# A change to a kernel

A Trainium2 kernel in Tile for eight cores. Each change is traced through the code before it is run; then its result is given, and at the end why.

## The inputs

From the reference program:

~~~python
kernel_name = 'mk_adj_preln_d2_adj_64_eb52b3'
_drawn_inputs = setup_float32
def setup_float32(seed: int = 0):
    np.random.seed(seed)
    _w = jnp.asarray
    def _rec_inputs():
        import jax
        import jax.numpy as jnp
        _gk = jax.random.key(0)
        x = -0.006082 + 1.001 * jax.random.normal(jax.random.fold_in(_gk, 1), (128, 128, 64), jnp.float32)
        _a = jax.random.bernoulli(jax.random.fold_in(_gk, 2), 0.0625, (128, 128, 128))
        _a = jnp.logical_or(_a, jnp.swapaxes(_a, -1, -2))
        _a = jnp.logical_or(_a, jnp.eye(128, dtype=bool))
        _af = _a.astype(jnp.float32)
        _af = _af * jax.random.uniform(jax.random.fold_in(_gk, 3), (128, 128, 128), jnp.float32, 0.05, 4.42607)
        adj = _af
        return x, adj
    x, adj = _rec_inputs()
    def _L0_gnn_setup():
        import jax, jax.numpy as jnp
        import numpy as np
        key = jax.random.key(0)
        ks = jax.random.split(key, 6)
        B, N, F, H, O = (2, 512, 64, 192, 64)
        x = jax.random.normal(ks[0], (B, N, F), dtype=jnp.float32)
        adj = jax.random.normal(ks[1], (B, N, N), dtype=jnp.float32)
        W1 = jax.random.normal(ks[2], (2 * F, H), dtype=jnp.float32) * (1.0 / np.sqrt(2 * F))
        b1 = jax.random.normal(ks[3], (H,), dtype=jnp.float32) * 0.02
        W2 = jax.random.normal(ks[4], (H, O), dtype=jnp.float32) * (1.0 / np.sqrt(H))
        b2 = jax.random.normal(ks[5], (O,), dtype=jnp.float32) * 0.02
        return {'x': x, 'adj': adj, 'W1': W1, 'b1': b1, 'W2': W2, 'b2': b2}
    _L0_gnn_all = _L0_gnn_setup()
    _L0_gnn_in = {k: v for k, v in _L0_gnn_all.items() if k in ('W1', 'b1', 'W2', 'b2', )}
    del _L0_gnn_all
    def _L1_gnn_setup():
        import jax, jax.numpy as jnp
        import numpy as np
        B, N, F_IN, F_OUT = (32, 2048, 64, 64)
        key = jax.random.key(0)
        k1, k2, k3 = jax.random.split(key, 3)
        vertices = jax.random.normal(k1, (B, N, F_IN), dtype=jnp.float32)
        g_mat = jax.random.uniform(k2, (B, N, N), dtype=jnp.float32)
        W = jax.random.normal(k3, (F_OUT, F_IN), dtype=jnp.float32) * (1.0 / np.sqrt(F_IN))
        return {'vertices': vertices, 'g_mat': g_mat, 'W': W}
    _L1_gnn_all = _L1_gnn_setup()
    _L1_gnn_in = {k: v for k, v in _L1_gnn_all.items() if k in ('W', )}
    del _L1_gnn_all
    return {
        "x": x,
        "adj": adj,
        "L0_gnn_W1": _L0_gnn_in["W1"],
        "L0_gnn_b1": _L0_gnn_in["b1"],
        "L0_gnn_W2": _L0_gnn_in["W2"],
        "L0_gnn_b2": _L0_gnn_in["b2"],
        "L1_gnn_W": _L1_gnn_in["W"],
    }
def setup_float32(seed=0):
    import zlib
    import numpy as np
    out = dict(_drawn_inputs(seed))
    spreads = {}
    factors = {}
    for name, (base, spread) in spreads.items():
        noise = np.random.default_rng([zlib.crc32(name.encode()), seed]).standard_normal(out[name].shape)
        drawn = base * np.exp(spread * noise) if base else spread * noise
        out[name] = jnp.asarray(drawn.astype(out[name].dtype))
    for name, factor in factors.items():
        out[name] = (out[name] * factor).astype(out[name].dtype)
    return out
def setup_inputs():
    return {k: jnp.asarray(v).astype(jnp.bfloat16) for k, v in setup_float32(0).items()}
~~~

## The kernel

This version passes the check below.

~~~python
from contextlib import ExitStack
import concourse.bass as bass
from concourse import mybir
from concourse.masks import make_identity, make_upper_triangular
BF = mybir.dt.bfloat16
F32 = mybir.dt.float32
ALU = mybir.AluOpType
ACTF = mybir.ActivationFunctionType
ENG = mybir.EngineType
NG = 16
NP = 8
F = 64
H = 192
T0 = 19
EB = 128
NON = 512.0
GROUPS = [[0], [1, 2], [3, 4], [5, 6], [7]]
SLOTG = [[0], [1, 2], [3, 4], [5, 6, 7]]
POOLT = ()
LAG = 3
FBP = 3
XH = T0 // 2
CHUNKS = ["A0", "B0", "A1", "B1", "XA", "XB", "L"]
def input_shard_spec():
    s = ("core_a", "core_b", "hbm")
    return {"x": (s, None, None), "adj": (s, None, None)}
def kernel(tc, ins, outs):
    nc = tc.nc
    x, adj, out = ins["x"], ins["adj"], outs[0]
    w1, b1, w2, b2, wl1 = (ins[k] for k in ("L0_gnn_W1", "L0_gnn_b1", "L0_gnn_W2", "L0_gnn_b2", "L1_gnn_W"))
    mm = nc.tensor.matmul
    kw = dict(skip_group_check=True)
    act = nc.scalar.activation
    dve, pool = nc.vector, nc.gpsimd
    with ExitStack() as es:
        cst = es.enter_context(tc.sbuf_pool(name="cst", bufs=1))
        wk = es.enter_context(tc.sbuf_pool(name="wk", bufs=2))
        wk3 = es.enter_context(tc.sbuf_pool(name="wk3", bufs=3))
        ev = es.enter_context(tc.sbuf_pool(name="ev", bufs=4))
        pg = es.enter_context(tc.psum_pool(name="pg", bufs=2))
        pa = es.enter_context(tc.psum_pool(name="pa", bufs=2))
        pm = es.enter_context(tc.psum_pool(name="pm", bufs=2))
        A = cst.tile([128, NG, 128], BF, name="A")
        X = cst.tile([128, NG, F], BF, name="X")
        W1 = cst.tile([128, 2, H], BF, name="W1")
        W2t = cst.tile([128, F], BF, name="W2t")
        W2bd = cst.tile([128, 128], BF, name="W2bd")
        Wn = cst.tile([128, 128], BF, name="Wn")
        b2r = cst.tile([128, 2, F], BF, name="b2r")
        b2p = cst.tile([128, 2, F], BF, name="b2p")
        b1b = cst.tile([128, 448], BF, name="b1b")
        h2s = [cst.tile([128, 192], BF, name=f"h2_{k}") for k in range(2)]
        b1T = cst.tile([128, 256], BF, name="b1T")
        W2x = cst.tile([128, F], BF, name="W2x")
        RC = cst.tile([128, 448], BF, name="RC")
        RN = cst.tile([128, 448], BF, name="RN")
        LP = cst.tile([128, 512], BF, name="LP")
        b1r = cst.tile([128, H], BF, name="b1r")
        VC = cst.tile([128, 128], BF, name="VC")
        ident = cst.tile([128, 128], BF, name="ident")
        tri = cst.tile([128, 128], BF, name="tri")
        stri = cst.tile([128, 128], BF, name="stri")
        trb = cst.tile([128, 128], BF, name="trb")
        iot = cst.tile([128, EB], F32, name="iot")
        iob = cst.tile([128, EB], F32, name="iob")
        o128 = cst.tile([128, 128], BF, name="o128")
        mhalf = cst.tile([128, NG], F32, name="mhalf")
        m128 = cst.tile([128, 128], BF, name="m128")
        one = cst.tile([128, 1], BF, name="one")
        S1 = cst.tile([128, H], BF, name="S1")
        W1bT = cst.tile([128, 256], BF, name="W1bT")
        WTbd = cst.tile([128, 128], BF, name="WTbd")
        XR = cst.tile([128, NG, F], F32, name="XR")
        adjT = cst.tile([128, NG * 128], BF, name="adjT")
        RK = cst.tile([128, NG * 128], BF, name="RK")
        mk = cst.tile([128, NG * 128], BF, name="mk")
        mvx = cst.tile([128, NG, 2], F32, name="mvx")
        rsx = cst.tile([128, NG], F32, name="rsx")
        mks = cst.tile([128, NG * 128], BF, name="mks")
        ne = cst.tile([128, NG], F32, name="ne")
        offs = cst.tile([128, 2, NG], F32, name="offs")
        offb = cst.tile([128, NG], BF, name="offb")
        E8 = [cst.tile([128, 8, 2, F], BF, name=f"E8_{p}") for p in range(NP)]
        def adj_load(eng, a, b):
            eng.dma_start(out=A[:, a:b, :], in_=adj[a:b].rearrange("g j k -> j g k"))
        def x_load(eng, a, b):
            eng.dma_start(out=X[:, a:b, :], in_=x[a:b].rearrange("g j f -> j g f"))
        def gcols(g, n=1):
            return slice(g * 128, (g + n) * 128)
        def layernorm_stats(xin, n, tag):
            st = wk.tile([128, n, 6], F32, name=f"st{tag}")
            mv = wk.tile([128, n, 2], F32, name=f"mv{tag}")
            for g in range(n):
                dve.bn_stats(out=st[:, g, :], in_=xin[:, g, :])
            for g in range(n):
                dve.bn_aggr(out=mv[:, g, :], in_=st[:, g, :])
            rs = wk.tile([128, n], F32, name=f"rs{tag}")
            pool.tensor_scalar(rs[:], mv[:, :, 1], 1e-5, None, op0=ALU.add)
            pool.tensor_tensor(rs[:], rs[:], mhalf[:, 0:n], op=ALU.pow)
            return mv, rs
        def ranks(grp):
            g0, n = 2 * grp[0], 2 * len(grp)
            c = gcols(g0, n)
            yield "P"
            pt = pm.tile([128, n * 128], BF, name="pt", tag="mp")
            for g in range(n):
                nc.tensor.transpose(pt[:, gcols(g)], A[:, g0 + g, :], ident[:])
            yield "E"
            act(adjT[:, c], pt[:], ACTF.Copy)
            dve.tensor_scalar(mk[:, c], adjT[:, c], 0.0, None, op0=ALU.is_gt)
            yield "P"
            pr = pm.tile([128, n * 128], F32, name="pr", tag="mp")
            mm(pr[:], lhsT=trb[:], rhs=mk[:, c], start=True, stop=True)
            yield "E"
            act(RK[:, c], pr[:], ACTF.Copy, bias=NON)
            dve.tensor_scalar(mks[:, c], RK[:, c], float(T0), None, op0=ALU.is_lt)
        def degrees(g0, n):
            yield "P"
            pd = pm.tile([128, n], F32, name="pd", tag="mp")
            for g in range(n):
                mm(pd[:, g : g + 1], lhsT=mk[:, gcols(g0 + g)], rhs=one[:], start=(g == 0), stop=True, **kw)
            yield "E"
            dve.tensor_scalar(ne[:, g0 : g0 + n], pd[:], float(T0), float(-T0), op0=ALU.min, op1=ALU.add)
            ov = wk.tile([128, n], BF, name="ov")
            dve.tensor_scalar(ov[:], pd[:], float(-T0), 0.0, op0=ALU.add, op1=ALU.max)
            yield "P"
            pf = pm.tile([128, 2, n], F32, name="pf", tag="mp")
            mm(pf[:, 0, :], lhsT=stri[:], rhs=ov[:], start=True, stop=True, **kw)
            mm(pf[:, 1, :], lhsT=tri[:], rhs=ov[:], start=False, stop=True, **kw)
            yield "E"
            act(offs[:, :, g0 : g0 + n], pf[:], ACTF.Copy)
            pool.tensor_copy(offb[:, g0 : g0 + n], offs[:, 0, g0 : g0 + n])
        def overflow_edges(grp, lohi, lob, res, pfx="", RK=RK):
            g0, n = 2 * grp[0], 2 * len(grp)
            pl = cst if pfx else wk
            yield "P"
            pk = pm.tile([128, n * 128], BF, name="pk", tag="mp")
            for g in range(n):
                nc.tensor.transpose(pk[:, gcols(g)], RK[:, gcols(g0 + g)], ident[:])
            yield "E"
            rkN = pl.tile([128, n, 128], BF, name=pfx + "rkN")
            act(rkN[:].rearrange("p g k -> p (g k)"), pk[:], ACTF.Copy)
            jl = pl.tile([128, n, EB], BF, name=pfx + "jl")
            jh = pl.tile([128, n, EB], BF, name=pfx + "jh")
            J = pl.tile([128, n, EB], BF, name=pfx + "J")
            for g in range(n):
                for k, t in ((0, jl), (1, jh)):
                    pool.tensor_scalar(t[:, g, :], iot[:], lohi[:, k, g0 + g : g0 + g + 1], None, op0=ALU.is_ge)
            pool.tensor_tensor(J[:], jl[:], jh[:], op=ALU.subtract)
            yield "E"
            yield "E"
            yield "P"
            pj = pm.tile([128, n * 128], BF, name="pj", tag="mp")
            for g in range(n):
                nc.tensor.transpose(pj[:, gcols(g)], J[:, g, :], ident[:])
            yield "E"
            JT = pl.tile([128, n, 128], BF, name=pfx + "JT")
            act(JT[:].rearrange("p g j -> p (g j)"), pj[:], ACTF.Copy)
            yield "P"
            pq = pm.tile([128, n, EB], F32, name="pq", tag="mp")
            for g in range(n):
                mm(pq[:, g, :], lhsT=rkN[:, g, :], rhs=J[:, g, :], start=(g == 0), stop=False, **kw)
                mm(pq[:, g, :], lhsT=lob[:, g0 + g : g0 + g + 1].broadcast_to([128, 128]), rhs=J[:, g, :], start=False, stop=True, **kw)
            yield "E"
            K = pl.tile([128, n, EB], BF, name=pfx + "K")
            dve.tensor_tensor(K[:], pq[:], iob[:].unsqueeze(1).broadcast_to([128, n, EB]), op=ALU.is_equal)
            for i, p in enumerate(grp):
                res[p] = (J, JT, K, 2 * i)
        def moments(g0, n):
            yield "E"
            st = wk.tile([128, n, 6], F32, name="sta")
            for g in range(0, n, 4):
                if g:
                    yield "E"
                m = min(g + 4, n)
                for u in range(g, m):
                    dve.bn_stats(out=st[:, u, :], in_=X[:, g0 + u, :])
                for u in range(g, m):
                    dve.bn_aggr(out=mvx[:, g0 + u, :], in_=st[:, u, :])
            c = slice(g0, g0 + n)
            pool.tensor_scalar(rsx[:, c], mvx[:, c, 1], 1e-5, None, op0=ALU.add)
            pool.tensor_tensor(rsx[:, c], rsx[:, c], mhalf[:, 0:n], op=ALU.pow)
        def nodes(p, res, pfx="", X=X, mvx=mvx, rsx=rsx):
            pl = cst if pfx else wk3
            yield "E"
            u = slice(2 * p, 2 * p + 2)
            hn = pl.tile([128, 2, F], BF, name=pfx + "hn")
            if p > 0:
                xm = pl.tile([128, 2, F], F32, name="xma")
                pool.tensor_tensor(xm[:], X[:, u, :], mvx[:, u, 0:1].broadcast_to([128, 2, F]), op=ALU.subtract)
                pool.tensor_tensor(hn[:], xm[:], rsx[:, u].unsqueeze(2).broadcast_to([128, 2, F]), op=ALU.mult)
                yield "E"
            else:
                for g in range(2):
                    dve.tensor_scalar(hn[:, g, :], X[:, 2 * p + g, :], mvx[:, 2 * p + g, 0:1], rsx[:, 2 * p + g : 2 * p + g + 1], op0=ALU.subtract, op1=ALU.mult)
            yield "P"
            ph = pm.tile([128, 128], BF, name="ph", tag="mp")
            nc.tensor.transpose(ph[:], hn[:].rearrange("p g f -> p (g f)"), ident[:])
            yield "E"
            hT = pl.tile([128, 128], BF, name=pfx + "hT")
            dve.tensor_scalar(hT[:], ph[:], 0.0, None, op0=ALU.max)
            yield "P"
            pc = pm.tile([128, 448], F32, name="pc", tag="mp")
            mm(pc[:], lhsT=hT[:], rhs=RC[:], start=True, stop=False)
            mm(pc[:], lhsT=m128[:], rhs=b1b[:], start=False, stop=True)
            yield "E"
            C = pl.tile([128, 448], BF, name=pfx + "C")
            act(C[:], pc[:], ACTF.Copy)
            d = res.setdefault(p, {})
            d["C"], d["hT"] = C, hT
            if not pfx:
                yield "P"
                pat = pm.tile([128, 512], F32, name="pat", tag="mp")
                for b in range(4):
                    mm(pat[:, gcols(b)], lhsT=LP[:, gcols(b)], rhs=hT[:], start=True, stop=True, **kw)
                yield "E"
                aT = pl.tile([128, 512], BF, name="aT")
                act(aT[:], pat[:], ACTF.Copy)
                ra = pl.tile([128, 512], BF, name="ra")
                dve.tensor_scalar(ra[:], aT[:], 0.0, None, op0=ALU.max)
                d["aT"], d["ra"] = aT, ra
            yield "P"
            pan = pm.tile([128, 448], F32, name="pan", tag="mp")
            mm(pan[:], lhsT=hT[:], rhs=RN[:], start=True, stop=True)
            yield "E"
            AN = pl.tile([128, 448], BF, name=pfx + "AN")
            act(AN[:], pan[:], ACTF.Copy)
            d["AN"] = AN
        def overflow_add(p, ovf, nd, acc, pfx=""):
            J, JT, K, o = ovf[p]
            C, AN = nd[p]["C"], nd[p]["AN"]
            pl = cst if pfx else wk
            yield "P"
            pe = pm.tile([128, 384], F32, name="pe", tag="mp")
            for g in range(2):
                mm(pe[:, gcols(g)], lhsT=C[:, gcols(g)], rhs=K[:, o + g, :], start=(g == 0), stop=False, **kw)
                mm(pe[:, gcols(g)], lhsT=AN[:, gcols(g)], rhs=J[:, o + g, :], start=False, stop=True, **kw)
            for M, oh in ((C, K), (AN, J)):
                for g in range(2):
                    mm(pe[:, 256:384], lhsT=M[:, 256 + 64 * g : 384 + 64 * g], rhs=oh[:, o + g, :], start=False, stop=(M is AN and g == 1), **kw)
            yield "E"
            RO = pl.tile([128, 384], BF, name=pfx + "RO")
            act(RO[:], pe[:], ACTF.Relu, scale=-1.0)
            yield "P"
            py = pm.tile([128, 256], F32, name="py", tag="mp")
            mm(py[:, 0:64], lhsT=RO[:, 0:128], rhs=W2t[:], start=True, stop=False, **kw)
            mm(py[:, 64:128], lhsT=RO[:, 128:256], rhs=W2t[:], start=False, stop=False, **kw)
            mm(py[:, 0:128], lhsT=RO[:, 256:384], rhs=W2bd[:], start=False, stop=True, **kw)
            if not pfx:
                mm(py[:, 128:256], lhsT=nd[p]["hT"][:], rhs=VC[:], start=False, stop=False, **kw)
                mm(py[:, 128:256], lhsT=o128[:], rhs=b2p[:].rearrange("p a f -> p (a f)"), start=False, stop=True, **kw)
            yield "E"
            Y = pl.tile([128, 128], BF, name=pfx + "Y")
            dve.tensor_tensor(Y[:], py[:, 0:128], b2r[:].rearrange("p a f -> p (a f)"), op=ALU.add)
            if not pfx:
                D = wk.tile([128, 128], BF, name="D")
                act(D[:], py[:, 128:256], ACTF.Copy)
            yield "P"
            if pfx:
                fa = pm.tile([128, 128], F32, name="fa", tag="mp")
                for g in range(2):
                    mm(fa[:, g * F : (g + 1) * F], lhsT=JT[:, o + g, :], rhs=Y[:, g * F : (g + 1) * F], start=(g == 0), stop=True, **kw)
                yield "E"
                dve.tensor_tensor(acc[p], fa[:].rearrange("p (g f) -> p g f", g=2), acc[p], op=ALU.add)
                return
            a, ra = acc[p], nd[p]["ra"]
            for g in range(2):
                o1, o2 = slice(g * F, (g + 1) * F), slice(128 + g * F, 128 + (g + 1) * F)
                mm(a[:, o1], lhsT=JT[:, o + g, :], rhs=Y[:, o1], start=False, stop=False, **kw)
                mm(a[:, o1], lhsT=mks[:, gcols(2 * p + g)], rhs=D[:, o1], start=False, stop=False, **kw)
                mm(a[:, o2], lhsT=ra[:, gcols(2 * g)], rhs=W2t[:], start=False, stop=False, **kw)
                mm(a[:, o2], lhsT=ra[:, gcols(2 * g + 1)], rhs=W2bd[:, 0:64], start=False, stop=True, **kw)
        def run(gen):
            for _ in gen:
                pass
        mx = []
        def fallback_count():
            allo = cst.tile([128, 1], F32, name="allo")
            dve.tensor_reduce(allo[:], offs[:, 1, :], axis=mybir.AxisListType.X, op=ALU.max)
            mxi = cst.tile([128, 1], mybir.dt.int32, name="mxi")
            dve.tensor_copy(mxi[:], allo[:])
            mx.append(mxi)
        def fallback():
            m = nc.values_load(mx[0][127:128, 0:1], min_val=0, max_val=128 * 128)
            with tc.If(m > EB, preferred_fallthrough_block=False):
                lohi = cst.tile([128, 2, 2], F32, name="lohi")
                lob = cst.tile([128, 2], BF, name="lob")
                fX = cst.tile([128, 2, F], BF, name="fX")
                fmv = cst.tile([128, 2, 2], F32, name="fmv")
                frs = cst.tile([128, 2], F32, name="frs")
                fRK = cst.tile([128, 256], BF, name="fRK")
                fS = cst.tile([128, 2, F], F32, name="fS")
                RKg = RK[:].rearrange("p (g j) -> p g j", g=NG)
                with tc.For_i(0, NG, 2) as g:
                    two = bass.ds(g, 2)
                    dve.tensor_copy(lohi[:], offs[:, :, two])
                    dve.tensor_copy(fX[:], X[:, two, :])
                    dve.tensor_copy(fmv[:], mvx[:, two, :])
                    dve.tensor_copy(frs[:], rsx[:, two])
                    dve.tensor_copy(fRK[:].rearrange("p (g j) -> p g j", g=2), RKg[:, two, :])
                    dve.memset(fS[:], 0.0)
                    with tc.For_i(EB, m, EB):
                        dve.tensor_scalar(lohi[:], lohi[:], float(-EB), None, op0=ALU.add)
                        dve.tensor_copy(lob[:], lohi[:, 0, :])
                        fo, fn = {}, {}
                        run(overflow_edges([0], lohi, lob, fo, "f", fRK))
                        run(nodes(0, fn, "f", fX, fmv, frs))
                        run(overflow_add(0, fo, fn, {0: fS[:]}, "f"))
                    dve.tensor_tensor(XR[:, two, :], XR[:, two, :], fS[:], op=ALU.add)
        def base(p, acc):
            a = acc[p]
            yield "E"
            for g in range(2):
                xr = XR[:, 2 * p + g, :]
                dve.scalar_tensor_tensor(xr, a[:, 128 + g * F : 192 + g * F], ne[:, 2 * p + g : 2 * p + g + 1], xr, op0=ALU.mult, op1=ALU.add)
            yield "E"
            xr = XR[:, 2 * p : 2 * p + 2, :]
            dve.tensor_tensor(xr, a[:, 0:128].rearrange("p (g f) -> p g f", g=2), xr, op=ALU.add)
        def tail(p, cc):
            xr = XR[:, 2 * p : 2 * p + 2, :]
            yield "E"
            mv, rs = layernorm_stats(xr, 2, "b")
            xm = wk.tile([128, 2, F], F32, name="xm")
            h2 = h2s[p % 2]
            (dve if p == NP - 1 else pool).tensor_tensor(xm[:], xr, mv[:, :, 0:1].broadcast_to([128, 2, F]), op=ALU.subtract)
            yield "E"
            if p < NP - 1:
                yield "E"
            dve.scalar_tensor_tensor(h2[:].rearrange("p (a f) -> p a f", f=F)[:, 0:3:2, :], xm[:], 0.0, rs[:].unsqueeze(2).broadcast_to([128, 2, F]), op0=ALU.max, op1=ALU.mult)
            yield "P"
            pg2 = pm.tile([128, 128], F32, name="pg2", tag="mp")
            for g in range(2):
                mm(pg2[:], lhsT=h2[:, 64 * g : 64 * g + 128], rhs=adjT[:, gcols(2 * p + g)], start=(g == 0), stop=(g == 1))
            yield "E"
            agT = wk.tile([128, 128], BF, name="agT")
            act(agT[:], pg2[:], ACTF.Copy)
            yield "P"
            po = pm.tile([128, 128], F32, name="po", tag="mp")
            mm(po[:], lhsT=agT[:], rhs=WTbd[:], start=True, stop=True, **kw)
            yield "E"
            y = cst.tile([128, 2, F], BF, name=f"y{p}")
            dve.tensor_tensor(y[:], po[:].rearrange("p (g f) -> p g f", g=2), xr, op=ALU.add)
            cc.remote_dma_broadcast_einops(E8[p][:], y[:], remote_sem=cc.sems[p], repeat="R p g f -> S p R g f")
        G = {}
        gdone = {}
        of_pair = {p: gi for gi, grp in enumerate(GROUPS) for p in grp}
        slotg = {p: gi for gi, grp in enumerate(SLOTG) for p in grp}
        def slot(gi, t):
            grp = SLOTG[gi]
            n = 256 * len(grp)
            if gi not in G:
                G[gi] = wk.tile([128, T0, n], BF, name="G")
            rk = RK[:, 256 * grp[0] : 256 * grp[0] + n]
            (pool if gi and t in POOLT else dve).tensor_scalar(G[gi][:, t, :], rk, float(t), None, op0=ALU.is_equal)
            gdone[gi] = t + 1
        def slots_upto(gi, t):
            for u in range(gdone.get(gi, 0), t):
                slot(gi, u)
        acc, nd, ovf = {}, {}, {}
        def gather(p, ch):
            gi = slotg[p]
            slots_upto(gi, {"0": 8, "1": 16, "A": 2 * XH, "B": 2 * XH, "L": T0}[ch[-1]])
            j0 = 256 * SLOTG[gi].index(p)
            C = nd[p]["C"]
            gp = pg.tile([128, 8, 128], F32, name="gp")
            px = None
            def gsl(g, u, m):
                return G[gi][:, u : u + m, j0 + g * 128 : j0 + (g + 1) * 128]
            def halves(dst, g, u, m):
                cx = C[:, 256 + 128 * g : 320 + 128 * g]
                for k in range(2):
                    mm(dst(k), lhsT=cx, rhs=gsl(g, u + k * XH, m), start=True, stop=True, **kw)
            if ch == "L":
                for g in range(2):
                    mm(gp[:, 4 * g : 4 * g + 3, :], lhsT=C[:, gcols(g)], rhs=gsl(g, 16, 3), start=True, stop=True, **kw)
                for g in range(2):
                    halves(lambda k: gp[64 * k : 64 * k + 64, 4 * g + 3, :], g, 8, 1)
                px = pm.tile([128, 128], F32, name="px", tag="mp")
                for g in range(2):
                    mm(px[64 * g : 64 * g + 64, :], lhsT=C[:, 256 + 128 * g : 320 + 128 * g], rhs=gsl(g, T0 - 1, 1), start=True, stop=True, **kw)
            elif ch[0] == "X":
                for u in (0, 4):
                    halves(lambda k: gp[64 * k : 64 * k + 64, u : u + 4, :], "AB".index(ch[1]), u, 4)
            else:
                g, t0 = "AB".index(ch[0]), 8 * int(ch[1])
                for u in (0, 4):
                    mm(gp[:, u : u + 4, :], lhsT=C[:, gcols(g)], rhs=gsl(g, t0 + u, 4), start=True, stop=True, **kw)
            return gp, px
        def evac(p, ch, gp):
            gp, px = gp
            Et = ev.tile([128, 8, 128], BF, name="E")
            act(Et[:], gp[:], ACTF.Copy)
            Em = None
            if px is not None:
                Em = wk.tile([128, 128], BF, name="Em")
                act(Em[:], px[:], ACTF.Copy)
            return Et, Em
        def slotmax(p, ch, Et):
            Et, Em = Et
            aT = nd[p]["aT"]
            R = ev.tile([128, 8, 128], BF, name="R")
            Rm = None
            if ch == "L":
                for g in range(2):
                    dve.tensor_tensor(R[:, 4 * g : 4 * g + 3, :], Et[:, 4 * g : 4 * g + 3, :], aT[:, gcols(2 * g)].unsqueeze(1).broadcast_to([128, 3, 128]), op=ALU.max)
                dve.tensor_tensor(R[:, 3:8:4, :], Et[:, 3:8:4, :], aT[:].rearrange("p (a j) -> p a j", a=4)[:, 1:4:2, :], op=ALU.max)
                Rm = wk.tile([128, 128], BF, name="Rm")
                for g in range(2):
                    h = slice(64 * g, 64 * g + 64)
                    dve.tensor_tensor(Rm[h, :], Em[h, :], aT[h, gcols(2 * g + 1)], op=ALU.max)
            else:
                b = {"A": 0, "B": 2}.get(ch[0], 1 if ch == "XA" else 3)
                dve.tensor_tensor(R[:], Et[:], aT[:, gcols(b)].unsqueeze(1).broadcast_to([128, 8, 128]), op=ALU.max)
            return R, Rm
        def slotsum(p, ch, R):
            R, Rm = R
            first = p not in acc
            if first:
                acc[p] = pa.tile([128, 512], F32, name="acc")
            a = acc[p]
            for u in range(8):
                if ch == "L":
                    g, w = u // 4, W2x if u % 4 == 3 else W2t
                elif ch[0] == "X":
                    g, w = "AB".index(ch[1]), W2x
                else:
                    g, w = "AB".index(ch[0]), W2t
                mm(a[:, g * F : (g + 1) * F], lhsT=R[:, u, :], rhs=w[:], start=first and u == 0, stop=False, **kw)
            if Rm is not None:
                mm(a[:, 0:128], lhsT=Rm[:], rhs=W2bd[:], start=False, stop=False, **kw)
        order = {ENG.PE, ENG.Activation, ENG.DVE, ENG.Pool}
        with tc.collective(replica_groups=[list(range(8))], shared_outs=[e[:] for e in E8], sems=8) as cc, tc.manual_schedule(engines=order):
            adj_load(nc.sync, 0, 2)
            x_load(nc.sync, 0, 2)
            for d in range(2):
                nc.scalar.dma_start(out=W1[64 * d : 64 * d + 64, :, :], in_=w1[:, :].rearrange("(a f) h -> f a h", a=2))
            make_identity(nc, ident[:])
            make_upper_triangular(nc, tri[:])
            for t in (RC, RN, LP, b1b):
                pool.memset(t[:], 0.0)
            nc.sync.dma_start(out=b1r[:], in_=b1[:].unsqueeze(0).broadcast_to([128, H]))
            nc.scalar.dma_start(out=W2t[:], in_=w2[0:128, :])
            adj_load(nc.sync, 2, 6)
            x_load(nc.sync, 2, 16)
            adj_load(nc.sync, 6, 10)
            adj_load(nc.sync, 10, 16)
            dve.memset(W2bd[:], 0.0)
            dve.memset(Wn[:], 0.0)
            dve.memset(mhalf[:], -0.5)
            dve.memset(m128[:], -1.0 / 128.0)
            dve.memset(o128[:], 1.0 / 128.0)
            dve.memset(one[:], 1.0)
            for t in h2s:
                dve.memset(t[:], 0.0)
            for d in (0, 64):
                pool.dma_start(out=W2bd[d : d + 64, d : d + 64], in_=w2[128:192, :])
                pool.dma_start(out=W2x[d : d + 64, :], in_=w2[128:192, :])
            pool.dma_start(out=b2r[:], in_=b2[:].unsqueeze(0).unsqueeze(0).broadcast_to([128, 2, F]))
            for d in (0, 64):
                pool.dma_start(out=Wn[d : d + 64, d : d + 64], in_=wl1[:, :])
            pool.dma_start(out=XR[:], in_=x.rearrange("g j f -> j g f"))
            pool.iota(iot[:], pattern=[[1, EB]], base=0, channel_multiplier=0, allow_small_or_imprecise_dtypes=True)
            pool.iota(iob[:], pattern=[[1, EB]], base=T0, channel_multiplier=0, allow_small_or_imprecise_dtypes=True)
            dve.tensor_tensor(stri[:], tri[:], ident[:], op=ALU.subtract)
            dve.scalar_tensor_tensor(trb[:], ident[:], -NON, stri[:], op0=ALU.mult, op1=ALU.add)
            def upto(gen, k):
                for _ in range(k):
                    next(gen, None)
            rg, lg, ng = ranks(GROUPS[0]), moments(0, 2), nodes(0, nd)
            upto(rg, 3)
            dve.tensor_tensor(S1[:], W1[:, 0, :], W1[:, 1, :], op=ALU.add)
            for g in range(2):
                h = slice(64 * g, 64 * g + 64)
                act(RC[h, gcols(g)], W1[h, 1, 0:128], ACTF.Copy)
                act(RC[h, 256 + 128 * g : 320 + 128 * g], W1[h, 1, 128:H], ACTF.Copy)
                dve.tensor_copy(b1b[:, gcols(g)], b1r[:, 0:128])
                dve.tensor_copy(b1b[:, 256 + 128 * g : 320 + 128 * g], b1r[:, 128:H])
            upto(rg, 1)
            run(lg)
            upto(ng, 2)
            run(rg)
            for g in range(2):
                h = slice(64 * g, 64 * g + 64)
                dve.tensor_copy(LP[h, gcols(2 * g)], S1[h, 0:128])
                dve.tensor_copy(LP[h, gcols(2 * g + 1)].rearrange("p (a f) -> p a f", a=2), S1[h, 128:H].unsqueeze(1).broadcast_to([64, 2, 64]))
                pool.tensor_scalar(RN[h, gcols(g)], S1[h, 0:128], -1.0, None, op0=ALU.mult)
                pool.tensor_scalar(RN[h, 256 + 128 * g : 320 + 128 * g], S1[h, 128:H], -1.0, None, op0=ALU.mult)
            upto(ng, 3)
            slots_upto(0, 4)
            upto(ng, 2)
            upto(ng, 1)
            slots_upto(0, 8)
            def weights():
                yield "P"
                pw = pm.tile([128, 640], BF, name="pw", tag="mp")
                nc.tensor.transpose(pw[:, 384:512], b1r[:, 0:128], ident[:])
                nc.tensor.transpose(pw[0:64, 512:640], b1r[:, 128:H], ident[:])
                nc.tensor.transpose(pw[:, 0:128], W1[:, 1, 0:128], ident[:])
                nc.tensor.transpose(pw[0:64, 128:256], W1[:, 1, 128:H], ident[:])
                nc.tensor.transpose(pw[:, 256:384], Wn[:], ident[:])
                yield "E"
                act(W1bT[:, 0:128], pw[:, 0:128], ACTF.Copy)
                act(W1bT[0:64, 128:256], pw[0:64, 128:256], ACTF.Copy)
                act(WTbd[:], pw[:, 256:384], ACTF.Copy)
                dve.tensor_copy(b1T[:, 0:128], pw[:, 384:512])
                dve.tensor_copy(b1T[0:64, 128:256], pw[0:64, 512:640])
                dve.memset(VC[:], 0.0)
                yield "P"
                pv = pm.tile([128, 2, F], F32, name="pv", tag="mp")
                for k, wT in enumerate((W1bT, b1T)):
                    mm(pv[:, k, :], lhsT=wT[:, 0:128], rhs=W2t[:], start=(k == 0), stop=False, **kw)
                    mm(pv[:, k, :], lhsT=wT[0:64, 128:256], rhs=W2bd[0:64, 0:64], start=False, stop=True, **kw)
                yield "E"
                for d in (0, 64):
                    act(VC[d : d + 64, d : d + 64], pv[d : d + 64, 0, :], ACTF.Copy, scale=-1.0)
                dve.tensor_tensor(b2p[:], pv[:, 1:2, :].broadcast_to([128, 2, F]), b2r[:], op=ALU.add)
            side = []
            done = set()
            def both(a, b):
                yield from a
                yield from b
            def add(key, gen, *needs):
                side.append([key, gen, None, needs])
            def ready(st):
                if not all(k in done for k in st[3]):
                    return None
                if st[2] is None:
                    st[2] = next(st[1])
                return st[2]
            def advance(st):
                st[2] = next(st[1], None)
                if st[2] is None:
                    side.remove(st)
                    done.add(st[0])
            def force(*keys):
                for st in list(side):
                    if st[0] in keys and st in side:
                        force(*st[3])
                        ready(st)
                        while st in side:
                            advance(st)
            def phase(ph, limit):
                k = 0
                for st in list(side):
                    if k == limit:
                        break
                    if ready(st) == ph:
                        advance(st)
                        k += 1
            add("w", weights())
            side.append(["n0", ng, "P", ("w",)])
            add("ln", moments(2, NG - 2))
            add("r1", ranks(GROUPS[1]))
            add("d0", degrees(0, 2))
            add("n1", nodes(1, nd), "ln")
            add("e0", overflow_edges(GROUPS[0], offs, offb, ovf), "d0")
            for k in range(2, len(GROUPS)):
                add(f"r{k}", ranks(GROUPS[k]))
            add("d1", degrees(2, NG - 2), *[f"r{k}" for k in range(1, len(GROUPS))])
            flow = [(p, ch) for p in range(NP) for ch in CHUNKS]
            N = len(flow)
            nchk = len(CHUNKS)
            gp, Et, R = {}, {}, {}
            for i in range(N + LAG):
                p, c = divmod(i, nchk)
                if i < N:
                    gi = of_pair[p]
                    if c == 0:
                        if p:
                            force(f"n{p}", *[f"r{of_pair[q]}" for q in SLOTG[slotg[p]]])
                        if p == FBP:
                            fallback()
                            done.add("fb")
                        add(f"o{p}", overflow_add(p, ovf, nd, acc), f"e{gi}", f"n{p}", f"s{p}")
                        if p == 0:
                            add("e1", overflow_edges(GROUPS[1], offs, offb, ovf), "d1")
                        elif p + 1 < NP:
                            add(f"n{p + 1}", nodes(p + 1, nd), "ln")
                            if gi + 1 < len(GROUPS) and GROUPS[gi][-1] == p:
                                add(f"e{gi + 1}", overflow_edges(GROUPS[gi + 1], offs, offb, ovf), "d1")
                    if p == FBP - 1 and c == 2:
                        force("d1")
                        fallback_count()
                    gp[i] = gather(*flow[i])
                phase("P", 2)
                if i >= LAG:
                    q, d = divmod(i - LAG, nchk)
                    if d == 0 and q >= 2:
                        force(f"b{q - 2}")
                    slotsum(*flow[i - LAG], R.pop(i - LAG))
                    if d == 0:
                        done.add(f"s{q}")
                    if d == nchk - 1:
                        side.insert(0, [f"b{q}", base(q, acc), None, (f"o{q}", "d1")])
                        side.insert(1, [f"t{q}", tail(q, cc), None, (f"b{q}", f"t{q - 1}" if q else "fb")])
                if i < N:
                    Et[i] = evac(*flow[i], gp.pop(i))
                if 1 <= i <= N:
                    R[i - 1] = slotmax(*flow[i - 1], Et.pop(i - 1))
                phase("E", 99)
                if i < N:
                    si = slotg[p]
                    grp = SLOTG[si]
                    if gdone[si] < T0:
                        slots_upto(si, min(T0, gdone[si] + 2))
                    elif si + 1 < len(SLOTG) and all(f"r{of_pair[q]}" in done for q in SLOTG[si + 1]):
                        k = (p - grp[0]) * nchk + c + 1
                        slots_upto(si + 1, -(-T0 * k // (nchk * len(grp))))
            while side:
                phase("P", 2)
                phase("E", 99)
            ov = out.rearrange("(r g) j f -> j r g f", r=8)
            for p in range(NP):
                cc.wait_inc(cc.sems[p], 16, acquire=[E8[p][:]])
                for g in range(2):
                    nc.sync.dma_start(out=ov[:, :, 2 * p + g, :], in_=E8[p][:, :, g, :])
~~~

## The check

Each version is built for the chip and then run in the instruction-level simulator with its race detector on. The run must end, and the outputs must be finite and agree with the reference within bounds. A version can fail by a data race, a semaphore race, a deadlock, NaN or inf, wrong values, a read of memory that it has not written, or a refusal by the build. The simulator fills memory that was never written with NaN and refuses most reads of bytes that still belong to an earlier tile. Tile gives a tile its slot at its first write; tiles of one tag take their slots in the order in which the code first writes them, while other ready work may be reordered; a deadlock over slots is found when the kernel is built.

## Change 1, to the kernel above

~~~diff
--- before.py
+++ after.py
@@ -64,6 +64,8 @@
         iot = cst.tile([128, EB], F32, name="iot")
         iob = cst.tile([128, EB], F32, name="iob")
         o128 = cst.tile([128, 128], BF, name="o128")
+        zero = cst.tile([128, 1], F32, name="zero")
+        warm = cst.tile([128, 1], F32, name="warm")
         mhalf = cst.tile([128, NG], F32, name="mhalf")
         m128 = cst.tile([128, 128], BF, name="m128")
         one = cst.tile([128, 1], BF, name="one")
@@ -196,13 +198,17 @@
             yield "P"
             ph = pm.tile([128, 128], BF, name="ph", tag="mp")
             nc.tensor.transpose(ph[:], hn[:].rearrange("p g f -> p (g f)"), ident[:])
+            def bias():
+                pc = pm.tile([128, 448], F32, name="pc", tag="mp")
+                mm(pc[:], lhsT=m128[:], rhs=b1b[:], start=True, stop=False)
+                return pc
+            pc = bias() if p == 0 and not pfx else None
             yield "E"
             hT = pl.tile([128, 128], BF, name=pfx + "hT")
             dve.tensor_scalar(hT[:], ph[:], 0.0, None, op0=ALU.max)
             yield "P"
-            pc = pm.tile([128, 448], F32, name="pc", tag="mp")
-            mm(pc[:], lhsT=hT[:], rhs=RC[:], start=True, stop=False)
-            mm(pc[:], lhsT=m128[:], rhs=b1b[:], start=False, stop=True)
+            pc = pc or bias()
+            mm(pc[:], lhsT=hT[:], rhs=RC[:], start=False, stop=True)
             yield "E"
             C = pl.tile([128, 448], BF, name=pfx + "C")
             act(C[:], pc[:], ACTF.Copy)
@@ -431,60 +437,68 @@
         order = {ENG.PE, ENG.Activation, ENG.DVE, ENG.Pool}
         with tc.collective(replica_groups=[list(range(8))], shared_outs=[e[:] for e in E8], sems=8) as cc, tc.manual_schedule(engines=order):
             adj_load(nc.sync, 0, 2)
+            for d in (0, 64):
+                nc.scalar.dma_start(out=W1[d : d + 64, :, :], in_=w1[:, :].rearrange("(a f) h -> f a h", a=2))
             x_load(nc.sync, 0, 2)
-            for d in range(2):
-                nc.scalar.dma_start(out=W1[64 * d : 64 * d + 64, :, :], in_=w1[:, :].rearrange("(a f) h -> f a h", a=2))
             make_identity(nc, ident[:])
             make_upper_triangular(nc, tri[:])
-            for t in (RC, RN, LP, b1b):
-                pool.memset(t[:], 0.0)
+            dve.memset(zero[:], 0.0)
+            dve.memset(Wn[:], 0.0)
+            for t in (RC, LP):
+                dve.memset(t[:], 0.0)
+            act(warm[:], zero[:], ACTF.Copy)
             nc.sync.dma_start(out=b1r[:], in_=b1[:].unsqueeze(0).broadcast_to([128, H]))
-            nc.scalar.dma_start(out=W2t[:], in_=w2[0:128, :])
+            nc.sync.dma_start(out=W2t[:], in_=w2[0:128, :])
+            for d in (0, 64):
+                nc.sync.dma_start(out=W2x[d : d + 64, :], in_=w2[128:192, :])
             adj_load(nc.sync, 2, 6)
             x_load(nc.sync, 2, 16)
+            nc.sync.dma_start(out=b2r[:], in_=b2[:].unsqueeze(0).unsqueeze(0).broadcast_to([128, 2, F]))
+            for d in (0, 64):
+                nc.sync.dma_start(out=Wn[d : d + 64, d : d + 64], in_=wl1[:, :])
             adj_load(nc.sync, 6, 10)
             adj_load(nc.sync, 10, 16)
-            dve.memset(W2bd[:], 0.0)
-            dve.memset(Wn[:], 0.0)
-            dve.memset(mhalf[:], -0.5)
-            dve.memset(m128[:], -1.0 / 128.0)
-            dve.memset(o128[:], 1.0 / 128.0)
-            dve.memset(one[:], 1.0)
-            for t in h2s:
-                dve.memset(t[:], 0.0)
-            for d in (0, 64):
-                pool.dma_start(out=W2bd[d : d + 64, d : d + 64], in_=w2[128:192, :])
-                pool.dma_start(out=W2x[d : d + 64, :], in_=w2[128:192, :])
-            pool.dma_start(out=b2r[:], in_=b2[:].unsqueeze(0).unsqueeze(0).broadcast_to([128, 2, F]))
-            for d in (0, 64):
-                pool.dma_start(out=Wn[d : d + 64, d : d + 64], in_=wl1[:, :])
-            pool.dma_start(out=XR[:], in_=x.rearrange("g j f -> j g f"))
-            pool.iota(iot[:], pattern=[[1, EB]], base=0, channel_multiplier=0, allow_small_or_imprecise_dtypes=True)
-            pool.iota(iob[:], pattern=[[1, EB]], base=T0, channel_multiplier=0, allow_small_or_imprecise_dtypes=True)
             dve.tensor_tensor(stri[:], tri[:], ident[:], op=ALU.subtract)
             dve.scalar_tensor_tensor(trb[:], ident[:], -NON, stri[:], op0=ALU.mult, op1=ALU.add)
+            pool.memset(m128[:], -1.0 / 128.0)
+            pool.memset(mhalf[:], -0.5)
+            pool.memset(b1b[:, 320:384], 0.0)
             def upto(gen, k):
                 for _ in range(k):
                     next(gen, None)
             rg, lg, ng = ranks(GROUPS[0]), moments(0, 2), nodes(0, nd)
-            upto(rg, 3)
+            upto(rg, 2)
+            run(lg)
+            upto(rg, 1)
             dve.tensor_tensor(S1[:], W1[:, 0, :], W1[:, 1, :], op=ALU.add)
             for g in range(2):
                 h = slice(64 * g, 64 * g + 64)
                 act(RC[h, gcols(g)], W1[h, 1, 0:128], ACTF.Copy)
                 act(RC[h, 256 + 128 * g : 320 + 128 * g], W1[h, 1, 128:H], ACTF.Copy)
-                dve.tensor_copy(b1b[:, gcols(g)], b1r[:, 0:128])
-                dve.tensor_copy(b1b[:, 256 + 128 * g : 320 + 128 * g], b1r[:, 128:H])
+                pool.tensor_copy(b1b[:, gcols(g)], b1r[:, 0:128])
+                pool.tensor_copy(b1b[:, 256 + 128 * g : 320 + 128 * g], b1r[:, 128:H])
             upto(rg, 1)
-            run(lg)
             upto(ng, 2)
             run(rg)
             for g in range(2):
                 h = slice(64 * g, 64 * g + 64)
                 dve.tensor_copy(LP[h, gcols(2 * g)], S1[h, 0:128])
                 dve.tensor_copy(LP[h, gcols(2 * g + 1)].rearrange("p (a f) -> p a f", a=2), S1[h, 128:H].unsqueeze(1).broadcast_to([64, 2, 64]))
+            pool.memset(RN[:], 0.0)
+            pool.memset(o128[:], 1.0 / 128.0)
+            pool.memset(one[:], 1.0)
+            for g in range(2):
+                h = slice(64 * g, 64 * g + 64)
                 pool.tensor_scalar(RN[h, gcols(g)], S1[h, 0:128], -1.0, None, op0=ALU.mult)
                 pool.tensor_scalar(RN[h, 256 + 128 * g : 320 + 128 * g], S1[h, 128:H], -1.0, None, op0=ALU.mult)
+            pool.iota(iot[:], pattern=[[1, EB]], base=0, channel_multiplier=0, allow_small_or_imprecise_dtypes=True)
+            pool.iota(iob[:], pattern=[[1, EB]], base=T0, channel_multiplier=0, allow_small_or_imprecise_dtypes=True)
+            pool.memset(W2bd[:], 0.0)
+            for d in (0, 64):
+                pool.tensor_copy(W2bd[d : d + 64, d : d + 64], W2x[d : d + 64, :])
+            for t in h2s:
+                pool.memset(t[:], 0.0)
+            pool.dma_start(out=XR[:], in_=x.rearrange("g j f -> j g f"))
             upto(ng, 3)
             slots_upto(0, 4)
             upto(ng, 2)
~~~

### Trace

1. Hunks in order.
 - a: two constants, `zero` and `warm`, [128,1] F32, in `cst`.
 - b: in `nodes`, the bias matmul into `pc` (pool `pm`, tag `mp`, two slots) becomes the opening matmul. For p == 0 outside the fallback it is issued right after the `ph` transpose.
 - c: in the prologue, the W1 loads move earlier. W2t, W2x, b2r and Wn go through `nc.sync`. Memsets move between DVE and Pool.
 - d: `b1b` is cleared only at columns 320:384, and its copies move to Pool.
 - e: `run(lg)` moves between the second and third steps of `rg`.
 - f: RN, o128, one, iot, iob, W2bd, h2s and XR are set up later, and W2bd is built by Pool copies from W2x.

2. Hunk b, values. `mm(pc[:], lhsT=m128[:], rhs=b1b[:], start=True, stop=False)` covers all 448 columns (1792 bytes, inside one 2 KiB bank) on 128 partitions. `mm(pc[:], lhsT=hT[:], rhs=RC[:], start=False, stop=True)` covers the same region. The PSUM page of the Trainium skill says the first matmul of a group clears the written bits and overwrites, and that later ones add where a bit is set. Every element is set by the bias matmul, so the sum is hT.T@RC plus 128·(−1/128)·b1, the same terms as before in another order. Does another start=True hit that bank in between? `ph` lies in the other `mp` slot, in a different bank, and is written before `pc`. Between the two `pc` matmuls for p == 0 the program issues only the DVE `hT` line, since `upto(ng, 3)` walks all of it without another generator. The group is intact.

3. Hunk b, slots. Trace the `mp` tiles in order: `pt` (rg step 2), `pr` (rg step 4), `ph`, `pc`, `pat`, then `pw`.
 - `ph` takes the slot of `pt`, whose reader is `act(adjT[:, c], pt[:], ...)`, issued earlier.
 - `pc` takes the slot of `pr`, whose reader `act(RK[:, c], pr[:], ...)` was issued by `run(rg)`, before `upto(ng, 3)`.
 - Both slots are then held while `hT` reads `ph` on DVE; that needs only the transpose, which is already ahead on PE.
 - `pat` needs `ph` freed; its reader `hT` precedes it. `pw` comes after the `C` copy that frees `pc`.

 Every release waits on instructions earlier in program order, and the four compute engines keep that order. No cycle forms.

4. Hunk b, the other callers. For p ≥ 1 `pc` is None before the yield, so `pc = pc or bias()` allocates in the same step as the old code. The fallback calls `nodes(0, fn, "f", ...)`, where `not pfx` is false, so it does the same. For p == 0 the `or` tests a tile object's truth value. Nothing printed defines a falsy tile; if it were falsy, a second bias tile would be allocated. The printed lines give no ground for that.

5. Hunk d: is every `b1b` column written before the bias matmul? The copies give 0:128 and 256:320 for g = 0, then 128:256 and 384:448 for g = 1. The memset gives 320:384. Together they make 0..448 with no gap. The copies are issued before the second `upto(rg, 1)`, the matmul at `upto(ng, 3)`. The source `b1r` comes from a sync DMA issued earlier, and Tile tracks the dependency to Pool and then PE. The `m128` memset on Pool also precedes. Columns 320:384 remain zero, matching the old full clear.

6. RC, LP and RN. RC and LP are cleared by DVE at the top. ACT fills the RC blocks and DVE the LP blocks later, so each write-after-write is ordered by Tile. RN: `pool.memset(RN[:], 0.0)` sits ahead of the Pool `tensor_scalar` writes, which is why the second loop over g was split off. RN is first read by `pan`, in the side generator n0, later still. RN's second source, S1, is written by DVE before both.

7. Hunk e: the step count of `rg`. Before, 3 + 1 steps then run; now 2 + 1 + 1 then run. So `pt` is issued at step 2, `adjT`/`mk` at step 3, `pr` at step 4, and RK/mks in the run. `trb` is written on DVE before any step. `run(lg)` needs `mhalf`: `pool.memset(mhalf[:], -0.5)` is issued before `rg` is even created, ahead of the `pow` on the same engine, with Tile adding any wait. `hn` for p = 0 reads mvx and rsx after `run(lg)`. DVE now does the bn_stats before `mk`; it waits on the x load only, and that DMA depends on nothing computed.

8. Hunk f: first readers of the late constants.
 - `one`: `degrees` (d0). `iot`, `iob`: `overflow_edges`. `o128`: `overflow_add`. `h2s`: `tail`. All of these generators run from the main loop, which follows the whole prologue.
 - W2bd is first read in `weights()` (`W2bd[0:64, 0:64]`), also from the side list. The full memset precedes the two diagonal copies, so off-diagonal blocks are zero. The copy source `W2x[d : d + 64, :]` holds `w2[128:192, :]` on both halves, which is exactly what the old DMAs put into W2bd. Both operands are bf16 in SBUF, on the same partitions.
 - XR keeps `pool.dma_start`; it casts bf16 to F32, and the DMA page of the Trainium skill ties casting to the GpSimd queue. First use is in `base`, far later.

9. DMAs moved to sync: W2t, W2x, b2r and Wn are all bf16 to bf16, plain copies or a broadcast source, so no cast lands on HWDGE. Wn is cleared by `dve.memset(Wn[:], 0.0)` before its block loads, and Tile orders the overlap. The sync queue could stall on that memset, but DVE reaches it near the start with nothing in front that depends on sync. W1 uses d in (0, 64) with the slice d:d+64, the same two halves.

10. `act(warm[:], zero[:], ACTF.Copy)`: `zero` is written by DVE first; both operands are F32 SBUF [128,1]; nothing reads `warm`. Removed DVE memsets all have a Pool or DVE successor: W2bd, Wn, mhalf, m128, o128, one and h2s are each accounted for above. SBUF grows by two tiny constants; no near-limit sum arises. PSUM tiles are unchanged in number and size.

11. Pool queue order, as a deadlock question. Pool waits on DVE (mvx), then on the b1r DMA, then S1, then the W2x DMA. DVE waits on Pool for rsx, issued before the b1b copies. PE's bias matmul waits on Pool's b1b copies, which wait only on a DMA. Each arrow points backwards in program order, so the chain is acyclic.

12. Weighing: no step left a fault. The riskiest new access is the early bias matmul reading a partially cleared `b1b` while holding the second `mp` slot. The reads are closed by `pool.memset(b1b[:, 320:384], 0.0)` together with the four copies, and the slot by the RK copy issued in `run(rg)`. The remaining doubt is the truth test on a tile object. The forecast is that this version passes.

Verdict before the run: it passes the check (chance of passing: 90 in 100).

### Result

The version passed the check.

## Why change 1 passed

A near version deadlocked:

~~~text
concourse.bass_interp.DeadlockException: Deadlock detected!
Tile pc_1495 (needed by I-1496, InstMatmult from kernel.py::202) is waiting for a slot of tag 'mp' of pool 'pm' (bufs=2); all of that tag's slots are held by ph_1493, po_1491.
If the tiles on a line above must be live at the same time, raise bufs= for their tag or give some of them another tag.
Core 0, ins I-1497, InstMatmult from kernel.py::430 deadlocked waiting for instruction I-1496, InstMatmult from kernel.py::202 to start in instruction I-1497
Core 0, ins I-1498, InstMatmult from kernel.py::430 deadlocked waiting for instruction I-1497, InstMatmult from kernel.py::430 to start in instruction I-1498
[cut]
~~~

From that version to this one:

~~~diff
--- before.py
+++ after.py
@@ -199,10 +199,14 @@
             ph = pm.tile([128, 128], BF, name="ph", tag="mp")
             nc.tensor.transpose(ph[:], hn[:].rearrange("p g f -> p (g f)"), ident[:])
-            pc = pm.tile([128, 448], F32, name="pc", tag="mp")
-            mm(pc[:], lhsT=m128[:], rhs=b1b[:], start=True, stop=False)
+            def bias():
+                pc = pm.tile([128, 448], F32, name="pc", tag="mp")
+                mm(pc[:], lhsT=m128[:], rhs=b1b[:], start=True, stop=False)
+                return pc
+            pc = bias() if p == 0 and not pfx else None
             yield "E"
             hT = pl.tile([128, 128], BF, name=pfx + "hT")
             dve.tensor_scalar(hT[:], ph[:], 0.0, None, op0=ALU.max)
             yield "P"
+            pc = pc or bias()
             mm(pc[:], lhsT=hT[:], rhs=RC[:], start=False, stop=True)
             yield "E"
~~~

Holding `ph` and opening `pc` in one step takes two of the `mp` tag's slots, and `pm` has `bufs=2`. `pc = bias() if p == 0 and not pfx else None` keeps that to the prologue. There `pt` and `pr` already have their readers issued, no `tail` is running, and `upto(ng, 3)` issues `hT`, which frees `ph`.

For later `p`, `nodes` is a side generator interleaved with others by `phase("P", 2)`. The near version opened `pc` there as well. Its message shows `pc_1495` waiting while `ph_1493` and `po_1491` hold both slots, so a `tail` had just opened `po`. Both tiles are freed by DVE lines, `hT` and the `y` add, that the code issues in a later step. By line count, the matmuls at `kernel.py::430` queued behind are those of `slotsum`.

The link that stops DVE is cut from the message. Likely an earlier DVE instruction, such as a `base` read of `acc`, needs those `slotsum` matmuls. In this version, `pc = pc or bias()` opens `pc` for later `p` only after `hT` has been issued.

The rule, from the message and the Tile statement under "The check": a tile waits for a free slot of its tag, and ordered engines wait behind it. The order of bias and product is sound, since one group opens with start=True.

On a chip. No chip run of this version is shown, and a pass in the simulator leaves that open.

The trace in hindsight. The forecast was right. Step 3 decided it for p == 0, by pairing each `mp` tile with a reader already issued; step 4 closed the rest by noting that for p ≥ 1 `pc` is allocated in the same step as the old code. It did not say what an early `pc` would meet there: a `po` held by `tail`. Step 4's open doubt, the truth test on a tile in `pc or bias()`, rested on unprinted builder behaviour; the pass shows that the build and run survive it.

To carry over. When a PSUM tile is opened earlier in a generator that is interleaved with others on ordered engines, count the slots of its tag held at that point by every generator, and check that each holder's reader can run without the instructions queued behind the new tile.
